# A change to a kernel

A Trainium2 kernel in raw Bass. Each change is traced through the code before it is run; then its result is given, and at the end why.

## The inputs

From the reference program:

~~~python
kernel_name = 'mk_decoder_preln_d1_seqx_r4_9a8624'
~~~

The reference program's inputs, by name, type and shape:

~~~text
x: float32 [8, 512, 256]
ctx_1024: float32 [8, 64, 256]
itok_BxS_8_8191: int32 [8, 512]
itok_BxS2_1_8191: int32 [8, 64]
mask_BxSxS2_if1: int32 [8, 512, 64]
L0_attn_Wq: float32 [256, 256]
L0_attn_Wk: float32 [256, 256]
L0_attn_Wv: float32 [256, 256]
L0_attn_Wf: float32 [256, 256]
L0_attn_g_norm_w: float32 [64]
L0_attn_Wo: float32 [256, 256]
L0_xattn_W_q: float32 [256, 256]
L0_xattn_W_k: float32 [256, 256]
L0_xattn_W_v: float32 [256, 256]
L0_xattn_W_o: float32 [256, 256]
L0_ffn_Wr: float32 [256, 8]
L0_ffn_W1: float32 [8, 256, 1024]
L0_ffn_W3: float32 [8, 256, 1024]
L0_ffn_W2: float32 [8, 1024, 256]
~~~

## The kernel

This version passes the check below. Parts that the changes do not touch are left out, as marked.

~~~python
from contextlib import ExitStack
import concourse.bass as bass
import numpy as np
from concourse import mybir
ALU = mybir.AluOpType
ACT = mybir.ActivationFunctionType
AX = mybir.AxisListType
F32 = mybir.dt.float32
I32 = mybir.dt.int32
U32 = mybir.dt.uint32
F32R = mybir.dt.float32r
BF16 = mybir.dt.bfloat16
P = 128
B, T, D = 8, 512, 256
NCH = B * T // P
CPB = T // P
KT = D // P
H, M = 4, 64
PAIRS1 = H // 2
GATE_NORM = 8.0
EPS = 1e-5
XH, XD, KL = 16, 16, 64
HPT = P // XD
PAIRS = XH // 2
VW = 2 * XD + 2
XSCALE = 1.0 / 4.0
HIDDEN = 1.0e38
E, F, TOPK = 8, 1024, 2
CAP = -(-B * T * TOPK * 5 // (4 * E))
SLOTS = E * CAP
GS = 256
GPE = CAP // GS
NG = E * GPE
GPL = 2 * GPE
FT = F // P
CLAMP = 10000.0
X2_LAG = 3
LAGS = 4
PARTS = 3
ONES_AT = KL
PLACES_AT = KL + PARTS
BIAS_ROWS = KL + PARTS + PARTS * PARTS
ROW = D + 2
# ... lines 44 to 49 stand in the diff
                  xwq_t, xwk_t, xwv_t, xwo_t, wr, w1, w3, w2, out):
    key_dram = nc.dram_tensor("key_biases", (3, B * XH, KL), BF16, kind="Internal").ap()
    query_dram = nc.dram_tensor("query_places", (NCH, PARTS * PARTS, P), BF16, kind="Internal").ap()
    xe_dram = nc.dram_tensor("expert_rows", (SLOTS, ROW), F32, kind="Internal").ap()
    ctx = ExitStack()
    with ctx:
        def sb(name, shape, dt=F32):
            return ctx.enter_context(nc.sbuf_tensor(name, shape, dt))
        def sem(name):
            return ctx.enter_context(nc.semaphore(name))
        ident = sb("ident", [P, P])
        half = sb("half", [P, P])
        neg_half = sb("neg_half", [P, 4])
        idle_v, idle_g = sb("idle_v", [P, 1]), sb("idle_g", [P, 3])
        before_experts = ExitStack()
        def setup(name, shape, dt=F32):
            return before_experts.enter_context(nc.sbuf_tensor(name, shape, dt))
        slope_of, slope = setup("slope_of", [P, B, XH]), setup("slope", [P, 1])
        kp_i = setup("kp_i", [P, KL], I32)
        kp, kp_top, kb = setup("kp", [P, KL]), setup("kp_top", [P, 1]), setup("kb", [P, PARTS, KL])
        kb_part = setup("kb_part", [P, PARTS, KL], BF16)
        sl, sl_part = setup("sl", [P, PARTS, XH]), setup("sl_part", [P, PARTS, XH], BF16)
        sl_wide = setup("sl_wide", [P, PARTS, XH, KL], BF16)
        qp_i, qp = setup("qp_i", [P, NCH], I32), setup("qp", [P, NCH])
        qp_row = setup("qp_row", [P, PARTS, P])
        qp_part = setup("qp_part", [P, PARTS, P], BF16)
        before_experts.close()
        raw_of = {m: sb(f"raw{m}", [P, 2, 4 * D]) for m in (1, 2, 0)}
        raw = [raw_of[m] for m in range(3)]
        w_even = [[sb(f"w{m}_even_{part}", [P, 2, 4 * D], F32R) for part in ("hi", "lo")] for m in range(3)]
# ... lines 80 to 85 left out
        before = part1("before", [P, P], BF16)
# ... lines 87 to 91 left out
        expert_no = part1("expert_no", [P, E])
# ... lines 93 to 97 left out
        wr_s = part1("wr_s", [P, KT, E])
# ... lines 99 to 148 left out
        r_lg, top, top_i = part1("r_lg", [P, E]), part1("top", [P, 8]), part1("top_i", [P, 8], U32)
        top_f = part1("top_f", [P, 2])
        hot = part1("hot", [P, 2, E])
        both = part1("both", [P, E], BF16)
        taken = part1("taken", [P, E])
        place = part1("place", [P, E])
        place_h = part1("place_h", [P, 2, E])
# ... lines 156 to 161 left out
        w_odd = [[sb(f"w{m}_odd_{part}", [P, 2, 4 * D], F32R) for part in ("hi", "lo")] for m in range(3)]
        w_s = [w_even, w_odd]
        xe = sb("xe", [P, 2, 2, ROW])
        about = sb("about", [P, 2, 2, 2])
        token = [[sb(f"token{i}{a}", [P, 1], U32) for a in range(2)] for i in range(2)]
        xe_t = [sb(f"xe_t_{part}", [P, 2, KT, GS], F32R) for part in ("hi", "lo")]
        h_a, h_f = sb("h_a", [P, 2, GS]), sb("h_f", [P, 2, GS])
        h_t = [sb(f"h_t_{part}", [P, 2, FT, GS], F32R) for part in ("hi", "lo")]
        y_s = sb("y_s", [P, 2, 2, D])
        banks = ctx.enter_context(nc.psum_tensor("banks", [P, 8 * 512], F32))
        bank = [banks[:, i * 512:(i + 1) * 512] for i in range(8)]
# ... lines 173 to 182 left out
        tile = {t: bank[i][:, :] for i, turn in enumerate(turns) for t, _ in turn}
        KEYS_AT = ("x_cols", "read")
        VALUES_AT = ("values", "p_cols", "x_cols", "read")
# ... lines 186 to 226 left out
        w_hi_ok, w_lo_ok, xe_hi_ok, h_hi_ok, h_lo_ok = sems("w_hi_ok w_lo_ok xe_hi_ok h_hi_ok h_lo_ok")
        xe_landed = [sem(f"xe_landed{i}") for i in range(2)]
        xet_mm, xet_ok, up_mm, silu_ok, gated_ok, dn_mm, y_ok = sems("xet_mm xet_ok up_mm silu_ok gated_ok dn_mm y_ok")
        about_ok, added, held = sem("about_ok"), sem("added"), sem("held")
        x2_stored = [sem(f"x2_stored{i}") for i in range(2)]
        spare_stored = sem("spare_stored")
        def over_chunks(step, behind=None):
            def at(b, c):
                def run(lag, work):
                    n = b * CPB + c - lag
                    if 0 <= n < NCH:
                        work(n, (c - lag) % CPB, b + (c - lag) // CPB)
                return run
            for s in range(NCH):
                step(at(s // CPB, s % CPB))
            for c in range(LAGS):
                step(at(B, c))
                if behind is not None:
                    behind(c)
        def bank_left(pe, name, n):
            turn = next(t for t in turns if name in [x for x, _ in t])
            i = [x for x, _ in turn].index(name)
            lag = turn[i][1]
            for j, (other, other_lag) in enumerate(turn):
                m = n + lag - other_lag - (1 if j >= i else 0)
                if isinstance(n, int):
                    m = min(m, NCH - 1)
                    if m >= 0:
# ... lines 255 to 268 stand in the diff
                return e + 1, (g - 1) * 2 + (f == 6)
            return None
        def later(n, k):
            return not isinstance(n, int) or n >= k
        def is_last(n, last):
            return isinstance(n, int) and n == last
        CONSTS = 11 + XH
        W_LOADS = 7 + B
        CHUNK_CONSTS = 9
        x_rows = x.rearrange("b (c p) d -> (b c p) d", p=P)
        mask_rows = mask.rearrange("b t k -> (b t) k")
        block = ctx.enter_context(nc.Block())
        @block.sync
        def _(sp):
            def feat(w):
                return w.rearrange("(k p) n -> p k n", p=P)
            def load_x(n, c):
                sp.dma_start(xin[:, c, :], x_rows[bass.ds(n * P, P), :]).then_inc(x_landed[c], 16)
            load_x(0, 0)
            for j, w, landed in ((2, wv, vf_landed), (3, wf, vf_landed), (0, wq, qk_landed), (1, wk, qk_landed)):
                sp.dma_start(w_in[:, :, j * D:(j + 1) * D], feat(w)).then_inc(landed, 16)
            sp.dma_start(ctx_s[:, :, :], feat(ctx_t)).then_inc(ctx_landed, 16)
            for j, w in ((1, xwk_t), (2, xwv_t)):
                sp.dma_start(xw[:, j, :, :], feat(w)).then_inc(ctx_landed, 16)
            sp.dma_start(wo_raw[:, :, :], feat(wo)).then_inc(w_landed, 16)
            gcol = gnorm.rearrange("(m a) -> m a", a=1)
            sp.dma_start(gn[0:M, :], gcol).then_inc(w_landed, 16)
            sp.dma_start(gn[M:2 * M, :], gcol).then_inc(w_landed, 16)
# ... lines 297 to 309 left out
            def load_expert(e):
                for m, (w, tiles) in enumerate(((w1, KT), (w3, KT), (w2, FT))):
# ... lines 312 to 341 left out
            def step(b, c, x_on=True):
                s = b * CPB + c
                if x_on:
                    nxt = (c + 1) % 4
                    if later(s, 3):
                        sp.wait_ge(x1_ok, s - 2)
                    sp.dma_start(xin[:, nxt, :], x_rows[bass.ds((s + 1) * P, P), :]).then_inc(x_landed[nxt], 16)
                if later(s, 2):
                    sp.wait_ge(hid_ok, s - 1)
                sp.dma_start(mask_i[:, c % 2, :], mask_rows[bass.ds(s * P, P), :]).then_inc(mask_landed[c % 2], 16)
                if later(s, 2):
                    load_places(s - 1)
                if c == 1 and later(b, 1):
                    load_key_rows(b)
                if later(s, X2_LAG):
                    store_x2(s - X2_LAG, (c - X2_LAG) % 2)
            for c in range(2 * CPB):
                step(c // CPB, c % CPB)
                if c == 0:
                    key_biases()
                if c < 4:
                    empty_rows(c)
            sp.wait_ge(ctx_mm, 1 + B // 2)
            sp.wait_ge(sl_landed, 16 * PARTS)
            load_expert(0)
            for s in range(2 * CPB, NCH):
                step(s // CPB, s % CPB, s < NCH - 1)
            load_places(NCH - 1)
            for n in range(NCH - X2_LAG, NCH):
                store_x2(n, n % 2)
            def load_group(g, par):
                sp.dma_start(xe[:, par, :, :], xe_dram[bass.ds(g * GS, GS), :].rearrange("(a p) d -> p a d", p=P))\
                  .then_inc(xe_landed[par], 16)
            for i in range(4):
                sp.wait_ge(sent[i], 16 * NCH // 2)
            for g in range(2):
                load_group(g, g)
            def group(d, j):
                g, par = d * GPL + j, j % 2
                if not isinstance(g, int) or g + 2 < NG:
                    sp.wait_ge(xet_mm, g + 1)
                    sp.wait_ge(about_ok, g + 1)
                    load_group(g + 2, par)
                if j % GPE == 0 and not (isinstance(d, int) and 2 * d + j // GPE == E - 1):
# ... lines 386 to 392 stand in the diff
            pool.wait_ge(consts_made, 1)
            pool.iota(empty[:, D:D + 1], [[0, 1]], base=SPARE, channel_multiplier=1,
                      allow_small_or_imprecise_dtypes=True).then_inc(consts_made, 1)
            pool.iota(token_no[:, :], [[P, NCH]], base=0, channel_multiplier=1,
                      allow_small_or_imprecise_dtypes=True).then_inc(consts_made, 1)
            def hold(i):
                return pool.tensor_tensor(idle_g[:, i:i + 1], half[:, 0:1], half[:, 0:1], ALU.add)
            def power(n, var, rstd, ready, done, used):
                if later(n, 1):
                    pool.wait_ge(used, n)
                pool.wait_ge(ready, n + 1)
                pool.tensor_tensor(rstd[:, :], var[:, :], neg_half[:, 0:var.shape[1]], ALU.pow).then_inc(done, 1)
            def f_power(n, c, b):
                power(n, f_var, f_rstd, f_vared, f_rstded, f_normed)
            pool.memset(ident[:, :], 0.0).then_inc(chunk_consts, 1)
            pool.memset(ones[:, :], 1.0).then_inc(chunk_consts, 1)
            pool.memset(half[:, :], 0.5).then_inc(chunk_consts, 1)
            pool.memset(neg_half[:, :], -0.5).then_inc(chunk_consts, 1)
            pool.memset(taken[:, :], 0.0).then_inc(chunk_consts, 1)
            pool.iota(expert_no[:, :], [[1, E]], base=0, channel_multiplier=0,
                      allow_small_or_imprecise_dtypes=True).then_inc(chunk_consts, 1)
            pool.wait_ge(chunk_consts, 3)
            pool.affine_select(out=ident[:, :], in_=ident[:, :], compare_op=ALU.not_equal, fill=1.0,
                               base=0, pattern=[[-1, P]], channel_multiplier=1).then_inc(chunk_consts, 1)
            pool.affine_select(out=tri_half[:, :], in_=half[:, :], compare_op=ALU.is_ge, fill=-0.5,
                               base=0, pattern=[[1, P]], channel_multiplier=-1).then_inc(chunk_consts, 1)
            pool.affine_select(out=causal[:, :], in_=ones[:, :], compare_op=ALU.is_ge, fill=0.0,
                               base=0, pattern=[[1, P]], channel_multiplier=-1).then_inc(chunk_consts, 1)
# ... lines 421 to 446 left out
            for j in range(PARTS):
                if j == 0:
                    pool.tensor_scalar(sl[:, 0, :], slopes[:, :], -1.0, None, ALU.mult).then_inc(sl_step, 1)
# ... lines 450 to 462 left out
            def keys(n, c, b):
                if c == 0:
# ... lines 465 to 468 left out
                    for h in range(KT):
                        pool.tensor_tensor(
# ... lines 471 to 474 left out
                            ALU.mult).then_inc(kbd_ok, 1)
# ... lines 476 to 484 left out
            def hidden_keys(n, c, b):
# ... lines 486 to 488 left out
                hold(2)
                pool.tensor_scalar(hid[:, :], mask_i[:, c % 2, :], 0.0, -HIDDEN, ALU.is_equal, ALU.mult)\
                    .then_inc(hid_ok, 1)
            def send_rows(n, c, b):
                par = c % 2
                if not later(n, 1):
                    pool.wait_ge(zeros_sent, 64)
                pool.wait_ge(slots_ok, n + 1)
                hold(0)
                for k in range(2):
                    pool.indirect_dma_start(
                        out=xe_dram, out_offset=bass.IndirectOffsetOnAxis(ap=send[:, par, k:k + 1], axis=0),
                        in_=r_xn[:, par, k, :], in_offset=None, bounds_check=SLOTS - 1, oob_is_err=False)\
                        .then_inc(sent[2 * par + k], 16)
            def f_power_later(n, c, b):
                if later(n, 1):
                    f_power(n, c, b)
            def step(run):
                run(0, f_power_later)
                run(2, values)
                run(1, head_power)
                run(4, send_rows)
                run(1, keys)
                run(3, r_power)
                run(1, hidden_keys)
                run(1, x_power)
            over_chunks(step)
            for i in range(2):
# ... lines 517 to 524 stand in the diff
                    hold(1).then_inc(held, 1)
                    pool.indirect_dma_start(
                        out=out, out_offset=bass.IndirectOffsetOnAxis(ap=token[par][a][:, :], axis=0),
# ... lines 528 to 534 stand in the diff
            act.preload_act_table_set("natural_log_exp_and_others")
            act.wait_ge(chunk_consts, CHUNK_CONSTS)
            def evacuate(n, dst, src, ready, used, done, amount=1.0):
                if later(n, 1):
                    act.wait_ge(used, n)
                act.wait_ge(ready, n + 1)
                act.activation(dst, src, ACT.Copy, scale=amount).then_inc(done, 1)
            def two(t):
                return t.rearrange("p (k t) -> p k t", k=2)
            def f_columns(n, c, b):
                evacuate(n, f_xnt[:, :, :], two(tile["f_cols"][:, 0:D]), f_cols_mm, qk_mm, f_cols_ok)
            def x_columns(n, c, b):
                evacuate(n, x_xnt[:, :, :], two(tile["x_cols"][:, 0:D]), x_cols_mm, xq_mm, x_cols_ok)
                if later(n, 1):
                    act.wait_ge(xs_mm, n)
                else:
                    act.wait_ge(consts_step, CONSTS)
                act.activation(query_rows[0:KL, :], tile["x_cols"][0:KL, D:D + P], ACT.Copy).then_inc(query_rows_ok, 1)
            def r_columns(n, c, b):
                evacuate(n, r_xnt[:, :, :], two(tile["r_cols"][:, 0:D]), r_cols_mm, rlg_mm, r_cols_ok)
            def x_queries(n, c, b):
                evacuate(n, xq_t[:, :, :], two(tile["xq"][:, 0:D]), xq_mm, xs_mm, xq_ok, XSCALE)
            def o_columns(n, c, b):
                evacuate(n, o_t[:, :, :], two(tile["o_cols"][:, 0:D]), o_mm, y_mm, o_ok)
            def xo_columns(n, c, b):
                evacuate(n, xo_t[:, :, :], two(tile["xo_cols"][:, 0:D]), xot_mm, xy_mm, xot_ok)
            def ks_columns(n, c, b):
                if later(n, 1):
# ... lines 563 to 566 left out
            def e_columns(n, c, b):
# ... lines 568 to 570 left out
                for k in range(2):
                    last = act.activation(e_t[:, 4 * k:4 * k + 4, :],
                                          tile[f"e_cols{k}"].rearrange("p (k t) -> p k t", k=4), ACT.Copy)
                last.then_inc(et_ok, 1)
            def context_keys(n, c, b):
                if not later(n, 1):
                    act.wait_ge(ctx_mm, 1)
                    for k in range(KT):
                        last = act.activation(k_all[:, k, :], tile[KEYS_AT[k]], ACT.Copy)
                    last.then_inc(k_made, 1)
# ... lines 581 to 642 left out
            def step(run):
                run(0, f_columns)
                run(3, xo_columns)
                run(0, f_absolute)
                run(4, router_exp)
                run(0, qk_sigmoid)
                run(0, one_minus)
                run(0, gates)
                run(1, o_columns)
                run(2, x_exp)
                run(0, ks_columns)
                run(0, context_keys)
                run(2, e_columns)
                run(1, x_columns)
                run(0, softmax_exp)
                run(3, r_columns)
                run(0, p_columns)
                run(1, x_queries)
                run(0, squares)
            def split_weights(e, par, piece):
                m, i = piece // 2, piece % 2
                act.wait_ge(raw_landed[m], e * 16 + 16)
                act.activation(w_s[par][m][0][:, i, :], raw[m][:, i, :], ACT.Copy).then_inc(w_hi_ok, 1)
            def behind(c):
                if c < 3:
                    for piece in (2 * c, 2 * c + 1):
                        split_weights(0, 0, piece)
            over_chunks(step, behind)
            def columns(g, par):
                act.wait_ge(xet_mm, g + 1)
                if later(g, 2):
                    act.wait_ge(up_mm, (g - 1) * FT)
                act.activation(xe_t[0][:, par, :, :].rearrange("p k t -> p (k t)"), bank[0][:, :], ACT.Copy)\
                   .then_inc(xe_hi_ok, 1)
# ... lines 677 to 683 stand in the diff
                g, par = d * GPL + j, j % 2
                for f in range(FT):
                    n = g * FT + f
                    act.wait_ge(up_mm, n + 1)
                    if later(n, 2):
                        act.wait_ge(gated_ok, n - 1)
                    act.activation(h_a[:, f % 2, :], bank[2 + f % 4][:, 0:GS], ACT.Silu).then_inc(silu_ok, 1)
                    if f:
                        hidden_high(g, par, f - 1)
                    if f == 1 and not is_last(g, NG - 1):
                        columns(g + 1, 1 - par)
# ... lines 695 to 704 stand in the diff
            for t in (*hk, *hv):
                dve.memset(t[:, :, :], 0.0).then_inc(halves_zeroed, 1)
            def hold():
                dve.memset(idle_v[:, :], 0.0)
            def statistics(n, src, st, mv, var, step_s, vared_s, rstded_s):
                dve.bn_stats(st[:, :], src).then_inc(step_s, 1)
                dve.wait_ge(step_s, 2 * n + 1)
                hold()
                dve.bn_aggr(mv[:, :], st[:, :]).then_inc(step_s, 1)
                dve.wait_ge(step_s, 2 * n + 2)
                if later(n, 1):
                    dve.wait_ge(rstded_s, n)
                dve.tensor_scalar(var[:, :], mv[:, 1:2], EPS, None, ALU.add).then_inc(vared_s, 1)
            def norm(n, src, dst, mv, rstd, rstded_s, normed_s):
                dve.wait_ge(rstded_s, n + 1)
                dve.tensor_scalar(dst, src, mv[:, 0:1], rstd[:, 0:1], ALU.subtract, ALU.mult).then_inc(normed_s, 1)
            def wide(t, n):
                return t.rearrange("p (h a) -> p h a", a=1).to_broadcast([P, t.shape[1], n])
            def heads(t):
                return t.rearrange("p (h m) -> p h m", h=H)
            def two(t):
                return t.rearrange("p (k t) -> p k t", k=2)
            causal_h = causal[:, :].rearrange("p (a b t) -> p a b t", a=1, b=1).to_broadcast([P, 2, 2, P])
            def double_context():
                dve.wait_ge(ctx_landed, 48)
                for k in range(KT):
                    dve.tensor_copy(ctx2[:, k, :, :, :],
                                    ctx_s[:, k, :].rearrange("p (b a k) -> p b a k", b=B, a=1).to_broadcast([P, B, 2, KL]))\
                       .then_inc(ctx_doubled, 1)
                dve.wait_ge(consts_step, CONSTS)
            def context_values(part):
                for b in range(part * B // 4, (part + 1) * B // 4):
                    dve.wait_ge(ctx_mm, 2 + b // 2)
                    dve.tensor_tensor(
# ... lines 739 to 741 left out
                        ALU.mult).then_inc(v_made, 1)
# ... lines 743 to 745 left out
            def small_tables():
                dve.wait_ge(w_landed, W_LOADS * 16)
                for k in range(KT):
                    dve.tensor_scalar(wo_s[:, k, :], wo_raw[:, k, :], gn[:, 0:1], None, ALU.mult).then_inc(small_made, 1)
# ... lines 750 to 756 left out
                dve.tensor_scalar(kb[:, 0, :], kp[:, :], kp_top[:, 0:1], slope[:, 0:1], ALU.subtract, ALU.mult).then_inc(kb_step, 1)
# ... lines 758 to 788 left out
            def queries_keys(n, c, b):
# ... lines 790 to 793 left out
                dve.tensor_tensor(q_t[:, c % 2, :, :], two(tile["qk"][:, 0:D]), two(qk_s[:, 0:D]), ALU.mult)
                dve.tensor_tensor(k_s[:, c % 2, :], tile["qk"][:, D:2 * D], qk_s[:, D:2 * D], ALU.mult).then_inc(qk_ok, 1)
            def slot_values(n, c, b):
# ... lines 797 to 801 left out
                dve.scalar_tensor_tensor(out=s_s[:, c % 2, :], in0=one_less[:, :], scalar=1.0, in1=down[:, :],
                                         op0=ALU.subtract, op1=ALU.mult, reverse0=True).then_inc(s_ok, 1)
            def start_states(n, c, b):
# ... lines 805 to 812 left out
                else:
                    for i in range(2):
                        own = (slice(M * i, M * i + M), slice(0, 2), slice(M * i, M * i + M))
                        dve.tensor_tensor(hk[c % 2][own], zk[own], two(decay[:, :])[own], ALU.mult)
                        last = dve.tensor_tensor(
                            hv[c % 2][own], zv[own],
                            two(tile["decay_cols"][:, 0:D])[M * i:M * i + M, :, 0:1].to_broadcast([M, 2, M]), ALU.mult)
                    last.then_inc(h_ok, 1)
# ... lines 821 to 825 left out
            def causal_scores(n, c, b):
# ... lines 827 to 829 left out
                dve.tensor_tensor(a_s[:, :, :].rearrange("p (m i) t -> p i m t", i=2), two_banks, causal_h, ALU.mult)\
                   .then_inc(a_ok, 1)
            def slot_logits(n, c, b):
                dve.wait_ge(logits_mm, n + 1)
                dve.wait_ge(gates_ok, n + 1)
                dve.tensor_tensor(lg[:, :, :], heads(tile["logits"][:, 0:D]), heads(up[:, c % 2, :]), ALU.mult).then_inc(lg_ok, 1)
# ... lines 836 to 841 left out
            def gate_probs(n, c, b):
# ... lines 843 to 845 left out
                dve.tensor_tensor(b_p[:, :], b_e[:, :, :].rearrange("p h m -> p (h m)"), up[:, c % 2, :], ALU.mult)\
# ... lines 847 to 852 left out
            def causal_mix(n, c, b):
# ... lines 854 to 856 left out
                dve.tensor_tensor(bt_s[:, :, :].rearrange("p (m i) t -> p i m t", i=2), two_banks, causal_h, ALU.mult)\
                   .then_inc(mix_ok, 1)
            def head_squares(n, c, b):
# ... lines 860 to 863 left out
                dve.tensor_tensor(b_t1[:, :], b_ss[:, :], b_rec[:, :], ALU.mult).then_inc(rms_step, 1)
            def head_squares2(n, c, b):
                dve.wait_ge(rms_step, 3 * n + 2)
                dve.tensor_tensor(b_t2[:, :], b_t1[:, :], b_rec[:, :], ALU.mult).then_inc(rms_step, 1)
# ... lines 868 to 870 left out
                dve.tensor_scalar(b_ms[:, :], b_t2[:, :], 1.0 / M, EPS, ALU.mult, ALU.add).then_inc(ms_ok, 1)
            def head_weights(n, c, b):
                dve.wait_ge(rms_ok, n + 1)
                dve.tensor_tensor(b_w[:, :], b_rms[:, :], b_rec[:, :], ALU.mult).then_inc(bw_ok, 1)
            def head_outputs(n, c, b):
# ... lines 876 to 878 left out
                dve.tensor_tensor(b_o[:, :, :], heads(tile["read"][:, 0:D]), wide(b_w[:, :], M), ALU.mult)\
# ... lines 880 to 905 left out
            def x_outputs(n, c, b):
# ... lines 907 to 909 left out
                dve.tensor_tensor(
# ... lines 911 to 914 left out
                    ALU.mult).then_inc(xo_ok, 1)
# ... lines 916 to 935 left out
            def top_two(n, c, b):
                dve.wait_ge(rlg_mm, n + 1)
                dve.tensor_scalar(r_lg[:, :], tile["r_logits"][:, 0:E], -CLAMP, CLAMP, ALU.max, ALU.min)\
# ... lines 939 to 957 left out
            def places(n, c, b):
# ... lines 959 to 961 left out
                dve.tensor_tensor(place[:, :], tile["counts"][:, 0:E], taken[:, :], ALU.add).then_inc(place_ok, 1)
                dve.wait_ge(place_ok, n + 1)
                dve.tensor_tensor(taken[:, :], tile["counts"][:, E:2 * E], taken[:, :], ALU.add).then_inc(taken_ok, 1)
                dve.tensor_tensor(place_h[:, :, :], hot[:, :, :],
                                  place[:, :].rearrange("p (a e) -> p a e", a=1).to_broadcast([P, 2, E]),
                                  ALU.mult).then_inc(route_step, 1)
                dve.tensor_scalar(base[:, :], top_f[:, :], float(CAP), None, ALU.mult).then_inc(route_step, 1)
# ... lines 969 to 975 left out
                dve.tensor_scalar(off_f[:, :], pos[:, :], float(CAP), SKIPPED, ALU.is_ge, ALU.mult)\
# ... lines 977 to 980 left out
                dve.tensor_tensor(r_xn[:, c % 2, 1, D + 1:ROW], r_p[:, :], r_e[:, :], ALU.mult)
# ... lines 982 to 991 left out
            def sum_and_values(n, c, b):
                softmax_sum(n, c, b)
                if not later(n, 1):
                    for part in (2, 3):
                        context_values(part)
# ... lines 997 to 1004 left out
            def step(run):
                run(0, f_statistics)
                run(0, f_norm_and_context)
                run(1, end_states)
                run(1, head_squares)
                run(1, head_squares2)
                run(2, x_maximum)
                run(1, head_weights)
                run(1, head_outputs)
                run(2, x_less)
                run(4, top_two)
                run(0, log_gates)
                run(4, places)
                run(0, queries_keys)
                run(0, slot_values)
                run(3, residual2)
                run(0, states_and_values)
                run(3, r_statistics)
                run(1, residual1)
                run(1, x_statistics)
                run(0, scores_and_context)
                run(1, x_norm)
                run(3, r_norm)
                run(0, slot_logits)
                run(0, gate_probs)
                run(0, sum_and_values)
                run(2, x_denominators)
                run(2, x_outputs)
                run(0, mix_and_tables)
            def split_weights(e, par, piece):
                m, i = piece // 2, piece % 2
                dve.wait_ge(w_hi_ok, e * PIECES + piece + 1)
                hi, lo = w_s[par][m]
                dve.tensor_tensor(lo[:, i, :], raw[m][:, i, :], hi[:, i, :], ALU.subtract).then_inc(w_lo_ok, 1)
            def behind(c):
                if c < 3:
                    for piece in (2 * c, 2 * c + 1):
                        split_weights(0, 0, piece)
            over_chunks(step, behind)
            def columns(g, par):
                dve.wait_ge(xe_hi_ok, g + 1)
                if later(g, 2):
                    dve.wait_ge(up_mm, (g - 1) * FT)
                hi, lo = (t[:, par, :, :].rearrange("p k t -> p (k t)") for t in xe_t)
                dve.tensor_tensor(lo, bank[0][:, :], hi, ALU.subtract).then_inc(xet_ok, 1)
            def gated(g, par, f):
                n = g * FT + f
                dve.wait_ge(silu_ok, n + 1)
                if later(n, 2):
                    dve.wait_ge(h_lo_ok, n - 1)
                dve.tensor_tensor(h_f[:, f % 2, :], bank[2 + f % 4][:, GS:2 * GS], h_a[:, f % 2, :], ALU.mult)\
                   .then_inc(gated_ok, 1)
# ... lines 1057 to 1079 stand in the diff
            for g in range(2):
                read_about(g, g)
            def group(d, j):
                g, par = d * GPL + j, j % 2
                for f in range(FT):
# ... lines 1085 to 1101 stand in the diff
            def flip(dst, tiles, done):
                for i, t in enumerate(tiles):
                    last = pe.transpose(dst[0:t.shape[1], i * P:(i + 1) * P], t, ident[:, :])
                last.then_inc(done, 1)
            def product(dst, pairs):
                for i, (lhs, rhs) in enumerate(pairs):
                    last = pe.matmul(dst, lhs, rhs, start=(i == 0), stop=(i == len(pairs) - 1))
                return last
            def halves(t):
                return [t[:, k * P:(k + 1) * P] for k in range(2)]
            def context_keys():
                pe.wait_ge(ctx_landed, 48)
                for m in range(KT):
                    last = product(tile[KEYS_AT[m]],
                                   [(xw[:, 1, k, m * P:(m + 1) * P], ctx_s[:, k, :]) for k in range(KT)])
                last.then_inc(ctx_mm, 1)
                pe.wait_ge(ctx_doubled, KT)
            def context_values(part):
                for b in range(part * B // 4, (part + 1) * B // 4):
                    last = product(tile[VALUES_AT[b // 2]][:, b % 2 * D:(b % 2 + 1) * D], [
                        (ctx2[:, k, b, :, :].rearrange("p a k -> p (a k)"), xw[:, 2, k, :]) for k in range(KT)])
                last.then_inc(ctx_mm, 1)
            def query_positions():
                pe.wait_ge(w_landed, W_LOADS * 16)
                pe.wait_ge(qp_step, 1)
                pe.wait_ge(v_made, 2 * B)
                pe.transpose(tile["xy"][0:NCH, 0:P], qp[:, :], ident[:, :]).then_inc(qp_mm, 1)
            pe.wait_ge(chunk_consts, CHUNK_CONSTS)
# ... lines 1130 to 1163 left out
            def sum_states(n, c, b):
# ... lines 1165 to 1168 left out
                for a, (keys, rows) in enumerate(((k_s, s_s), (s_s, v_s))):
                    for h in range(H):
                        i, cols = h % 2, slice(h * M, (h + 1) * M)
                        last = product(tile["sums"][M * i:M * i + M, a * D + h * M:a * D + (h + 1) * M],
                                       [(keys[:, c % 2, cols], rows[:, c % 2, cols])])
                last.then_inc(sums_mm, 1)
            def by_pair(names, keys, queries):
                for m in range(PAIRS1):
                    for i in range(2):
                        rows = slice(M * i, M * i + M)
                        last = product(tile[names[i]][:, m * P:(m + 1) * P], [(keys[rows, m, :], queries[rows, m, :])])
                return last
# ... lines 1181 to 1185 left out
            def with_states(dst, queries, states, weights, rows, weights_ok, n):
                for m in range(PAIRS1):
# ... lines 1188 to 1190 left out
                    for h in (2 * m, 2 * m + 1):
                        cols = slice(h * M, (h + 1) * M)
                        last = pe.matmul(dst[:, cols], weights[:, h, :], rows[:, cols], start=False, stop=(h % 2 == 1))
                return last
            def logits(n, c, b):
                pe.wait_ge(h_ok, n + 1)
                bank_left(pe, "logits", n)
                last = with_states(tile["logits"], q_t[:, c % 2, :, :], hk[c % 2], a_s, s_s[:, c % 2, :], a_ok, n)
                last.then_inc(logits_mm, 1)
# ... lines 1200 to 1210 left out
            def read_out(n, c, b):
                pe.wait_ge(p_ok, n + 1)
                bank_left(pe, "read", n)
                last = with_states(tile["read"], p_t, hv[c % 2], bt_s, v_s[:, c % 2, :], mix_ok, n)
                last.then_inc(read_mm, 1)
# ... lines 1216 to 1232 left out
            def x_queries(n, c, b):
                pe.wait_ge(x_cols_ok, n + 1)
                bank_left(pe, "xq", n)
                for m in range(2):
                    last = product(tile["xq"][:, m * P:(m + 1) * P],
                                   [(xw[:, 0, k, m * P:(m + 1) * P], x_xnt[:, k, :]) for k in range(KT)])
                last.then_inc(xq_mm, 1)
            def x_scores(n, c, b):
# ... lines 1241 to 1252 left out
                for k in range(KT):
                    for i in range(2):
                        rows = slice(P // 2 * i, P // 2 * (i + 1))
                        last = pe.matmul(tile[f"x_scores{i}"][:, k * D:(k + 1) * D], xq_t[rows, k, :],
                                         k_bd[rows, k, :, :].rearrange("p h k -> p (h k)"), start=False, stop=(k == KT - 1))
                last.then_inc(xs_mm, 1)
            def e_columns(n, c, b):
                pe.wait_ge(ex_ok, n + 1)
                for k in range(2):
                    bank_left(pe, f"e_cols{k}", n)
                    for j in range(4):
                        at = 8 * (j // 2) + 4 * k + 2 * (j % 2)
                        pair = ex[:, at:at + 2, :].rearrange("p h k -> p (h k)")
                        last = pe.transpose(tile[f"e_cols{k}"][:, j * P:(j + 1) * P], pair, ident[:, :])
                last.then_inc(et_mm, 1)
            def values(n, c, b):
# ... lines 1269 to 1271 left out
                for j in range(PAIRS):
                    last = product(tile["values"][:, j * VW:(j + 1) * VW], [(e_t[:, j, :], v_bd[:, j, :])])
                last.then_inc(av_mm, 1)
# ... lines 1275 to 1286 left out
            def r_logits(n, c, b):
                pe.wait_ge(r_cols_ok, n + 1)
                bank_left(pe, "r_logits", n)
                product(tile["r_logits"][:, 0:E], [(r_xnt[:, k, :], wr_s[:, k, :]) for k in range(KT)]).then_inc(rlg_mm, 1)
            def counts(n, c, b):
                pe.wait_ge(both_ok, n + 1)
                bank_left(pe, "counts", n)
                product(tile["counts"][:, 0:E], [(before[:, :], both[:, :])])
                product(tile["counts"][:, E:2 * E], [(all_b[:, :], both[:, :])]).then_inc(cnt_mm, 1)
# ... lines 1296 to 1316 left out
            def step(run):
                run(2, x_scores)
                run(0, f_columns)
                run(4, r_logits)
                run(3, xo_columns)
                run(0, project_vf)
                run(0, project_qk_and_context)
                run(1, o_columns)
                run(4, counts)
                run(0, sum_gates)
                run(3, x_project_o)
                run(0, decay_columns)
                run(0, ks_columns)
                run(1, project_o)
                run(0, scores_and_values)
                run(2, e_columns)
                run(0, logits_and_values)
                run(1, x_columns)
                run(2, values)
                run(3, r_columns)
                run(0, p_columns)
                run(1, x_queries)
                run(0, mix)
                run(0, sum_states)
                run(0, read_and_positions)
            over_chunks(step)
            def columns(g, par):
                pe.wait_ge(xe_landed[par], (g - par) * 8 + 16)
                if later(g, 1):
                    pe.wait_ge(xet_ok, g)
# ... lines 1347 to 1356 stand in the diff
                    to = bank[2 + f % 4]
                    for m in range(2):
                        last = split_product(to[:, m * GS:(m + 1) * GS], [
                            ([w[m][part][:, k, f * P:(f + 1) * P] for part in range(2)],
                             [xe_t[part][:, par, k, :] for part in range(2)]) for k in range(KT)])
                    last.then_inc(up_mm, 1)
            def results(d, j):
                g, par, w = d * GPL + j, j % 2, w_s[(j // GPE) % 2][2]
                pe.wait_ge(h_lo_ok, g * FT + FT)
# ... lines 1366 to 1388 stand in the diff
           L0_ffn_Wr, L0_ffn_W1, L0_ffn_W3, L0_ffn_W2):
    import concourse.bacc as bacc
    from concourse.bass_utils import run_bass_kernel_spmd
    laid_out = {
        "x": x, "qpos": itok_BxS_8_8191.reshape(NCH, P).T, "kpos": itok_BxS2_1_8191, "mask": mask_BxSxS2_if1,
        "ctx_t": ctx_1024.reshape(B * KL, D).T, "wq": L0_attn_Wq, "wk": L0_attn_Wk, "wv": L0_attn_Wv,
        "wf": L0_attn_Wf, "gnorm": L0_attn_g_norm_w, "wo": L0_attn_Wo, "xwq_t": L0_xattn_W_q.T,
        "xwk_t": L0_xattn_W_k.T, "xwv_t": L0_xattn_W_v.T, "xwo_t": L0_xattn_W_o.T, "wr": L0_ffn_Wr,
        "w1": L0_ffn_W1, "w3": L0_ffn_W3, "w2": L0_ffn_W2,
    }
    nc = bacc.Bacc("TRN2", target_bir_lowering=False, num_devices=1)
    arrays, args = {}, []
    for name, a in laid_out.items():
        a = np.ascontiguousarray(a)
        arrays[f"in_{name}"] = a
        args.append(nc.dram_tensor(f"in_{name}", a.shape, mybir.dt.from_np(a.dtype), kind="ExternalInput").ap())
    args.append(nc.dram_tensor("out_dram", (B * T + P, D), F32, kind="ExternalOutput").ap())
    decoder_layer(nc, *args)
    return run_bass_kernel_spmd(nc, [arrays], core_ids=[0]).results[0]["out_dram"][:B * T].reshape(B, T, D)
~~~

## The check

Each version is built for the chip and then run in the instruction-level simulator with its race detector on. The run must end, and the outputs must be finite and agree with the reference within bounds. A version can fail by a data race, a semaphore race, a deadlock, NaN or inf, wrong values, a read of memory that it has not written, or a refusal by the build. The simulator fills memory that was never written with NaN and refuses most reads of bytes that still belong to an earlier tile. The race detector takes semaphore waits and drains, with what follows from them, as order. Queue order serves between TensorE's matmuls and transposes, except in the row-tile case below; on another engine it does not order a compute instruction's write after an earlier compute instruction's read, whatever the distance. It also counts as data races, when nothing orders them, two engines on one PSUM bank and 32-partition quadrant, reads included; two matmuls from different row tiles of one tiling mode into one bank and quadrant; and two Pool instructions in which different Q7 cores both read or both write the same 16 partitions, the cores being counted from each operand's start partition. A wait on an engine's compute instruction covers its earlier compute instructions. Most reads of SBUF or PSUM bytes last written under another tensor's name are refused, padding included.

## Change 1, to the kernel above

~~~diff
--- before.py
+++ after.py
@@ -44,6 +44,7 @@
 SPARE = B * T
 ROUTE_STEPS = 11
 PIECES = 6
+RESULTS_AT = 3
 SLOPE = [float(v) for v in np.float32(2.0 ** (-8.0 / XH)) ** np.arange(1, XH + 1, dtype=np.float32)]
 SKIPPED = float(4 * SLOTS)
 def decoder_layer(nc, x, qpos, kpos, mask, ctx_t, wq, wk, wv, wf, gnorm, wo,
@@ -255,14 +256,10 @@
                         pe.wait_ge(left[other], m + 1)
                 elif j == (i - 1) % len(turn):
                     pe.wait_ge(left[other], m + 1)
-        def over_groups(eng, step):
-            for j in range(GPL):
-                step(0, j)
-            with eng.Fori(1, E // 2 - 1) as d:
+        def over_groups(step):
+            for d in range(E // 2):
                 for j in range(GPL):
                     step(d, j)
-            for j in range(GPL):
-                step(E // 2 - 1, j)
         def splits(d, j, f):
             e, g = 2 * d + j // GPE, j % GPE
             if g in (1, 2, 3) and f in (3, 6) and not is_last(e, E - 1):
@@ -386,7 +383,7 @@
                     e = 2 * d + j // GPE
                     sp.wait_ge(w_lo_ok, (e + 1) * PIECES)
                     load_expert(e + 1)
-            over_groups(sp, group)
+            over_groups(group)
         @block.gpsimd
         def _(pool):
             pool.memset(empty[:, :], 0.0).then_inc(consts_made, 1)
@@ -517,8 +514,8 @@
                 pool.wait_ge(x2_stored[i], 16 * NCH // 2)
             pool.wait_ge(spare_stored, 16)
             def add_rows(g, par):
-                pool.wait_ge(y_ok, g + 1)
                 for a in range(2):
+                    pool.wait_ge(y_ok, 2 * g + a + 1)
                     if a or later(g, 1):
                         pool.wait_ge(added, g * 32 + a * 16)
                         pool.wait_ge(held, g * 2 + a)
@@ -528,7 +525,7 @@
                         in_=y_s[:, par, a, :], in_offset=None, compute_op=ALU.add).then_inc(added, 16)
             def group(d, j):
                 add_rows(d * GPL + j, j % 2)
-            over_groups(pool, group)
+            over_groups(group)
             pool.wait_ge(added, NG * 32)
         @block.scalar
         def _(act):
@@ -677,7 +674,7 @@
             def hidden_high(g, par, f):
                 act.wait_ge(gated_ok, g * FT + f + 1)
                 if f == 0 and later(g, 2):
-                    act.wait_ge(dn_mm, g - 1)
+                    act.wait_ge(dn_mm, 2 * (g - 1))
                 act.activation(h_t[0][:, par, f, :], h_f[:, f % 2, :], ACT.Copy).then_inc(h_hi_ok, 1)
             columns(0, 0)
             def group(d, j):
@@ -695,10 +692,10 @@
                     if splits(d, j, f):
                         e, piece = splits(d, j, f)
                         if piece == 0 and later(g, GPE):
-                            act.wait_ge(dn_mm, g - 1)
+                            act.wait_ge(dn_mm, 2 * (g - 1))
                         split_weights(e, 1 - j // GPE, piece)
                 hidden_high(g, par, FT - 1)
-            over_groups(act, group)
+            over_groups(group)
         @block.vector
         def _(dve):
             dve.memset(tile["sums"], 0.0)
@@ -1057,23 +1054,22 @@
             def hidden_low(g, par, f):
                 dve.wait_ge(h_hi_ok, g * FT + f + 1)
                 if f == 0 and later(g, 2):
-                    dve.wait_ge(dn_mm, g - 1)
+                    dve.wait_ge(dn_mm, 2 * (g - 1))
                 dve.tensor_tensor(h_t[1][:, par, f, :], h_f[:, f % 2, :], h_t[0][:, par, f, :], ALU.subtract)\
                    .then_inc(h_lo_ok, 1)
             def results(g, par):
-                dve.wait_ge(dn_mm, g + 1)
                 if later(g, 2):
                     dve.wait_ge(added, (g - 1) * 32)
                 dve.wait_ge(about_ok, g + 1)
                 for a in range(2):
                     dve.tensor_copy(token[par][a][:, :], about[:, par, a, 0:1])
                 for a in range(2):
-                    last = dve.tensor_scalar(y_s[:, par, a, :], bank[6 + par][:, a * D:(a + 1) * D],
-                                             about[:, par, a, 1:2], None, ALU.mult)
-                last.then_inc(y_ok, 1)
+                    dve.wait_ge(dn_mm, 2 * g + a + 1)
+                    dve.tensor_scalar(y_s[:, par, a, :], bank[6 + par][:, a * D:(a + 1) * D],
+                                      about[:, par, a, 1:2], None, ALU.mult).then_inc(y_ok, 1)
             def read_about(g, par):
                 if later(g, 2):
-                    dve.wait_ge(y_ok, g - 1)
+                    dve.wait_ge(y_ok, 2 * (g - 1))
                 dve.wait_ge(xe_landed[par], (g - par) * 8 + 16)
                 dve.tensor_copy(about[:, par, :, :], xe[:, par, :, D:ROW]).then_inc(about_ok, 1)
             columns(0, 0)
@@ -1085,17 +1081,17 @@
                     gated(g, par, f)
                     if f:
                         hidden_low(g, par, f - 1)
+                    if f == RESULTS_AT - 1 and later(g, 1):
+                        results(g - 1, 1 - par)
+                        if not is_last(g, NG - 1):
+                            read_about(g + 1, 1 - par)
                     if f == 2 and not is_last(g, NG - 1):
                         columns(g + 1, 1 - par)
                     if splits(d, j, f):
                         e, piece = splits(d, j, f)
                         split_weights(e, 1 - j // GPE, piece)
                 hidden_low(g, par, FT - 1)
-                if later(g, 1):
-                    results(g - 1, 1 - par)
-                    if not is_last(g, NG - 1):
-                        read_about(g + 1, 1 - par)
-            over_groups(dve, group)
+            over_groups(group)
             results(NG - 1, 1)
         @block.tensor
         def _(pe):
@@ -1347,10 +1343,10 @@
                 flip(bank[0], [xe[:, par, a, k * P:(k + 1) * P] for k in range(KT) for a in range(2)], xet_mm)
             def split_product(dst, pairs):
                 return product(dst, [(lhs[i], rhs[k]) for lhs, rhs in pairs for i, k in ((0, 0), (0, 1), (1, 0))])
-            def hidden(g, j):
+            def hidden(g, j, some):
                 par, w = j % 2, w_s[j // GPE]
                 pe.wait_ge(xet_ok, g + 1)
-                for f in range(FT):
+                for f in some:
                     n = g * FT + f
                     if later(n, 4):
                         pe.wait_ge(gated_ok, n - 3)
@@ -1366,23 +1362,25 @@
                 if j % GPE == 0:
                     pe.wait_ge(w_lo_ok, (2 * d + j // GPE + 1) * PIECES)
                 if later(g, 2):
-                    pe.wait_ge(y_ok, g - 1)
+                    pe.wait_ge(y_ok, 2 * (g - 1))
                 for a in range(2):
-                    last = split_product(bank[6 + par][:, a * D:(a + 1) * D], [
+                    split_product(bank[6 + par][:, a * D:(a + 1) * D], [
                         ([h_t[part][:, par, f, a * P:(a + 1) * P] for part in range(2)],
-                         [w[part][:, f // 4, (f % 4) * D:(f % 4 + 1) * D] for part in range(2)]) for f in range(FT)])
-                last.then_inc(dn_mm, 1)
+                         [w[part][:, f // 4, (f % 4) * D:(f % 4 + 1) * D] for part in range(2)]) for f in range(FT)])\
+                        .then_inc(dn_mm, 1)
             def group(d, j):
                 g = d * GPL + j
+                if j % GPE == 0:
+                    pe.wait_ge(w_lo_ok, (2 * d + j // GPE) * PIECES + 4)
+                hidden(g, j, range(0, 1))
                 if not is_last(g, NG - 1):
                     columns(g + 1, 1 - j % 2)
-                if j % GPE == 0:
-                    pe.wait_ge(w_lo_ok, (2 * d + j // GPE) * PIECES + 4)
-                hidden(g, j)
+                hidden(g, j, range(1, RESULTS_AT))
                 if later(g, 1):
-                    results(d, j - 1)
+                    results((g - 1) // GPL, (g - 1) % GPL)
+                hidden(g, j, range(RESULTS_AT, FT))
             columns(0, 0)
-            over_groups(pe, group)
+            over_groups(group)
             results(E // 2 - 1, GPL - 1)
 def kernel(x, ctx_1024, itok_BxS_8_8191, itok_BxS2_1_8191, mask_BxSxS2_if1, L0_attn_Wq, L0_attn_Wk, L0_attn_Wv,
            L0_attn_Wf, L0_attn_g_norm_w, L0_attn_Wo, L0_xattn_W_q, L0_xattn_W_k, L0_xattn_W_v, L0_xattn_W_o,
~~~

### Trace

1. The diff, hunk by hunk.
- `RESULTS_AT = 3`, a new constant.
- `over_groups` loses `Fori`; plain Python loops, so `g`, `d`, `e` are ints on all five engines. The callers drop the engine argument.
- Pool `add_rows`: the `y_ok` wait moves inside the `a` loop, value `2*g+a+1`.
- ACT `hidden_high` and the `piece == 0` wait: `dn_mm` at `2*(g-1)`.
- DVE `hidden_low`: the same. `results`: one `dn_mm` wait and one `y_ok` increment per half of `bank[6+par]`. `read_about`: `y_ok` at `2*(g-1)`.
- DVE `group`: `results(g-1)` and `read_about(g+1)` move to `f == 2`, ahead of `columns`.
- PE `hidden` takes a range; `results` increments `dn_mm` per half and waits on `y_ok` at `2*(g-1)`; the order becomes f=0, `columns(g+1)`, f=1,2, `results(g-1)`, f=3..7.

2. Constants. CAP = 8·512·2·5/32 = 1280, GPE = 5, NG = 40, GPL = 10, FT = 8, D = 256. `banks` is [128, 4096] fp32 and `bank[i]` is 512 columns, 2 KiB. So `bank[6+par][:, 0:256]` and `bank[6+par][:, 256:512]` lie in one bank, both on all 128 partitions.

3. Rescaled counts. Both `dn_mm` and `y_ok` now rise by 2 per group.
- `dn_mm >= 2*(g-1)`: for g=2 this is 2, both halves of group 0, the last reader of `h_t[...][:, 0]`. For g=39 it is 76, groups 0..37. Same meaning as the old `g-1`.
- PE `y_ok >= 2*(g-1)`: for g=2 it is 2, both reads of bank 6 by group 0. The overwrite is covered.
- `read_about(g)`: for g=2, `y_ok >= 2` covers the `tensor_scalar` reads of `about[:, 0]` and the earlier token copies, since a wait on an engine's compute instruction covers its earlier compute instructions.
- Final values are 80 each; Pool's last wait is 2·39+1+1 = 80. Reachable.

4. The index in `results((g-1)//GPL, (g-1)%GPL)`. For g=10 it gives d=0, j=9: g=9, par=1, `w_s[(9//5)%2]` = `w_s[1]`, expert 1. For g=1: d=0, j=0, waits `w_lo_ok >= 6`, met by `behind`. For g=6: j=5, waits `w_lo_ok >= 12`; expert 1's six pieces are split in groups 1..3. No stall, right weights.

5. Does the new order deadlock? PE `results(g-1)` needs `h_lo_ok >= g*8`, from DVE's last `hidden_low` in group g-1, which precedes group g on DVE. DVE at `f == 2` of group g needs `dn_mm`; PE reaches `results(g-1)` after f=2. Its up-projection f=2 waits `gated_ok >= n-3`, which is f=6 of group g-1, already issued. PE `columns(g+1)` waits `xet_ok >= g+1` (DVE `columns(g)`, issued in group g-1) and `xe_landed` for group g+1. SP loads that group after `xet_mm >= g` and `about_ok >= g`; `about_ok` reaches g at `read_about(g-1)`, in group g-2. DVE `read_about(g+1)` needs the same load. DVE `columns(g+1)` needs `xe_hi_ok >= g+2`, from ACT at f=1, which needs `xet_mm >= g+2` and `up_mm >= g*8`, both before PE's f=1. Each wait points backwards; no cycle.

6. `added` wait in DVE `results(g)`: `(g-1)*32`, Pool's adds for groups 0..g-2. Those need `y_ok >= 2(g-2)+2`, issued two `results` earlier. For g=2: `added >= 32` needs `y_ok >= 2`, from `results(0)`. Both adds of group 0 have then finished reading `y_s[:, 0]` and `token[0]`.

7. Pool per half. `add_rows(0)`, a=0 waits `y_ok >= 1`: the first `tensor_scalar`, which wrote `y_s[:, 0, 0, :]` and follows both token copies on DVE. a=1 waits `y_ok >= 2` and `added >= 16`. While the a=0 DMA reads `y_s[:, 0, 0]`, DVE writes `y_s[:, 0, 1]`: disjoint SBUF bytes. The a=0 DMA's data and offsets are ordered.

8. Weight overwrite on ACT. `splits` at g=6 (j=6), f=3: e=2, piece 0, into `w_s[0][0]`, after `dn_mm >= 10`, groups 0..4, all of expert 0's down-projections. The up-projections that read `w_s[0][0]` precede those on PE. DVE's `lo` write follows through `w_hi_ok`. The same holds at g=11 with `dn_mm >= 20` for `w_s[1]`.

9. The PSUM bank in `results`. Does anything keep DVE off bank 6+par while PE still writes it? Group 0, par=0, bank 6.
- PE: `split_product(bank[6][:, 0:256], ...)`, 8·3 = 24 matmuls, the last with `.then_inc(dn_mm, 1)`, giving `dn_mm = 1`.
- PE: the loop goes to a=1 with no wait inside it: 24 matmuls into `bank[6][:, 256:512]`, giving `dn_mm = 2`.
- DVE a=0: `dve.wait_ge(dn_mm, 2*g+a+1)` = 1, then `tensor_scalar` reads `bank[6][:, 0:256]` and increments `y_ok` to 1.
- PE's only `y_ok` wait stands before the `a` loop, and is skipped for g<2. For g=2 it is `y_ok >= 2`, about group 0, not about group 2's first half, which would be value 5.
So the DVE read of half 0 is ordered after PE's half 0, but neither before nor after PE's half 1.

10. Does another DVE wait close it indirectly? Before the read, DVE has waited in group 1 on `silu_ok` for f=2 (behind `up_mm` of f=2, issued before `results(0)` on PE), `h_hi_ok` for f=1, and `about_ok >= 1`. None follows a PE instruction later than the first half of `results(0)`. For g≥2 the `added` wait concerns group g-2. The old `dve.wait_ge(dn_mm, g + 1)`, incremented after the second half, was the line that closed this, and it is removed. The Trainium skill, "PSUM — Partial Sum Buffer", states that two engines on one bank and quadrant collide even at disjoint columns, and says to guard by bank and quadrant, not by address. The check counts the same pair as a data race. All four quadrants overlap here, and the pair recurs in each of the 40 groups, including the final `results(NG - 1, 1)` on bank 7.

11. Remaining places. `start=True` on the second half clears only written-bits of bank 6, after half 0's group has ended; values stay. Bank 0: PE `columns(g+1)` follows `xet_ok >= g+1`, which follows ACT's read through `xe_hi_ok`. Banks 2..5 keep the `gated_ok >= n-3` wait. Lines 1347 onward that are printed are unchanged. No new tensor or semaphore is allocated. Unrolling grows PE's stream to about 40·(96+48+4) ≈ 5900 instructions for this phase; the Trainium skill does not say that a straight stream has a length limit, and no printed line refuses it.

12. Weighing. The counts, indices and wait graph close in steps 3 to 8. One unordered pair remains: DVE's read of `bank[6][:, 0:256]` against PE's matmuls into `bank[6][:, 256:512]`. It lacks an ordering on every schedule and is first met at `results(0)` during group 1, before any output is final. A build refusal from unrolling is only possible and unsupported by printed lines. The forecast is a data race, a PSUM bank conflict between TensorE and VectorE.

Verdict before the run: it fails with a data race (chance of passing: 4 in 100).

### Result

The version failed with a data race.

~~~text
PsumBankConflict: PSUM bank conflict (core 0): DVE READ(banks) and the earlier PE WRITE(banks) both use PSUM bank 6, partitions 0-31, and nothing orders them: the earlier instruction is PE instruction #3144 and engine DVE is only synchronized with PE instructions through #3125.
Prior Instruction I-20656 :  PE Matmult out=[dt.float32@banks_set+3328:[[4096, 128], [1, 256]]] in=[dt.float32r@w2_even_hi_set+1536:[[2048, 128], [1, 256]], dt.float32r@h_t_hi_set+1664:[[4096, 128], [1, 128]]] start_tensor_calc=False stop_tensor_calc=False tile_size=(128, 128) tile_position=(0, 0) 
Current Instruction I-11011 : DVE TensorScalarPtr wait:S[dn_mm]>=1 out=[dt.float32@y_s_set:[[1024, 128], [1, 256]]] in=[dt.float32@banks_set+3072:[[4096, 128], [1, 256]], dt.float32@about_set+1:[[8, 128], [1, 1]]] op0=AluOpType.mult reverse0=False op1=AluOpType.bypass reverse1=False apply_transpose=False is_tensor_scalar_addr=False is_scalar_tensor_tensor=False is_tensor_tensor_scan=False negate_second_output=False  update:S[y_ok]++1
~~~

## Trying a fix

Steps 9 and 10 found it: DVE waits `dn_mm` >= 1 and reads `banks` from 3072; PE #3144 writes from 3328, both in bank 6, and DVE knows PE only through #3125. Both DVE reads need the second half's count, `2 * g + 2`; Pool's per-half handoff can stay.

~~~diff
--- before.py
+++ after.py
@@ -1064,6 +1064,6 @@
                 for a in range(2):
                     dve.tensor_copy(token[par][a][:, :], about[:, par, a, 0:1])
+                dve.wait_ge(dn_mm, 2 * g + 2)
                 for a in range(2):
-                    dve.wait_ge(dn_mm, 2 * g + a + 1)
                     dve.tensor_scalar(y_s[:, par, a, :], bank[6 + par][:, a * D:(a + 1) * D],
                                       about[:, par, a, 1:2], None, ALU.mult).then_inc(y_ok, 1)
~~~

With `dn_mm` at `2 * g + 2`, both PE halves end before either DVE read of bank 6 or 7, and `y_ok` at `2 * (g - 1)` still guards the bank's reuse. The count is reachable: PE issues both halves without a wait between them, up to 80. No tensor or increment is added. The remaining risk is a hidden fault in the unrolled order, or in left-out lines; the printed waits close, so a pass is likely. Chance of passing: 91 in 100.

The patched version passed the check.

The run confirms the cause: with `dve.wait_ge(dn_mm, 2 * g + 2)` before the loop, the patched version passes; it was not run on a chip. The patch cures the fault and restores the old order there. It gives up the overlap of VectorE's first half with TensorE's second. `y_ok` still rises per half, so Pool's first add may start before VectorE's second multiply. Unrolling and the new order were tested only together.

## Why change 1 failed

The rule stands in the check and in the Trainium skill, "PSUM — Partial Sum Buffer": two engines must not use one bank and quadrant at once, even at disjoint columns. Before the change both halves shared a bank too, protected by `dve.wait_ge(dn_mm, g + 1)` on a single increment after both. A chip could be harmed as well: that page reports a collision error and mostly wrong reads when the accesses overlap.

The trace in hindsight. Step 9 decided it, and step 10 ruled out an indirect wait and gave the rule.

Step 11 is false in one sentence: "Lines 1347 onward that are printed are unchanged" does not hold for the diff, which changes PE's `hidden`, `results` and `group` after that line.

The patched version keeps the unrolled loops and the new order, so the doubt in step 11 about a build refusal and the deadlock question of step 5 are settled for the build and the simulator. No second fault showed.

To carry over. When a semaphore on a matmul result is split into one increment per column range, check whether the ranges share a 512-column fp32 bank and quadrant. If they do, the reader of the first range must not be released while TensorE still writes the next.
